# A change to a kernel

A Trainium2 kernel in raw Bass. Each change is traced through the code before it is run; then its result is given, and at the end why.

## The inputs

From the reference program:

~~~python
kernel_name = 'mk_metaformer_d1_conv_nchw512_r4_dc0041'
~~~

The reference program's inputs, by name, type and shape:

~~~text
x: float32 [16, 128, 28, 28]
L0_conv_dw_w: float32 [128, 1, 3, 3]
L0_conv_dw_b: float32 [128]
L0_conv_bn1_g: float32 [128]
L0_conv_bn1_b: float32 [128]
L0_conv_bn1_m: float32 [128]
L0_conv_bn1_v: float32 [128]
L0_conv_pw_w: float32 [128, 128, 1, 1]
L0_conv_pw_b: float32 [128]
L0_conv_bn2_g: float32 [128]
L0_conv_bn2_b: float32 [128]
L0_conv_bn2_m: float32 [128]
L0_conv_bn2_v: float32 [128]
L0_ffn_Wr: float32 [128, 8]
L0_ffn_W1: float32 [8, 128, 512]
L0_ffn_b1: float32 [8, 512]
L0_ffn_W2: float32 [8, 512, 128]
L0_ffn_b2: float32 [8, 128]
~~~

## The kernel

This version passes the check below. Parts that the changes do not touch are left out, as marked.

~~~python
from contextlib import ExitStack
import concourse.bass as bass
from concourse import mybir
ALU = mybir.AluOpType
ACT = mybir.ActivationFunctionType
AX_X = mybir.AxisListType.X
F32 = mybir.dt.float32
F16 = mybir.dt.float16
I32 = mybir.dt.int32
U32 = mybir.dt.uint32
ds = bass.ds
B, C, H, W = 16, 128, 28, 28
HW = H * W
P = 112
TPI = HW // P
TILES = B * TPI
N = B * HW
E, F, CAP = 8, 512, 1024
SB = CAP // 128
# ... lines 20 to 22 left out
HALF = HW // 2
LINES = H // 2
PW = W + 2
HS = CAP // 2
HC = C // 2
# ... lines 28 to 38 left out
LIMIT = float(CAP - B * OFFSET)
UNROLL = 5
BUFS = 4
ENDS = 4
SECOND = E // 2
# ... lines 44 to 49 stand in the diff
            step(pair, u)
    with eng.Fori(LOOP_FIRST, LOOP_END) as pair:
        for u in range(2):
            step(pair, u)
# ... lines 54 to 59 left out
    img, use = pair * 2 + o, pair + o // 2
    active = not isinstance(pair, int) or 0 <= img < B
    return active, img, o % 2, use
def since(number, first):
    return not isinstance(number, int) or number >= first
def build(nc, x, dw_w, dw_b, bn1_g, bn1_b, bn1_m, bn1_v, pw_w, pw_b, bn2_g, bn2_b, bn2_m, bn2_v,
# ... lines 66 to 70 left out
    with ExitStack() as ctx:
        def sb(name, shape, dt=F32):
            return ctx.enter_context(nc.sbuf_tensor(name, shape, dt))
        def sem(name):
            return ctx.enter_context(nc.semaphore(name))
        def pair_of(name):
            return [sem(f"{name}{q}") for q in range(2)]
# ... lines 78 to 81 left out
        rows_t = rows_dram.rearrange("(p i t) c -> p i t c", p=P, t=TPI)
        y_t = y_dram.rearrange("(p i t) c -> p i t c", p=P, t=TPI)
        psA, psB, psC, psD = (ctx.enter_context(nc.psum_tensor(f"ps{n}", [128, 2, 512], F32)) for n in "ABCD")
# ... lines 85 to 91 stand in the diff
        part_i = sb("part_i", [P, 3], I32)
        tile_col = sb("tile_col", [P, 1])
        slot_row = sb("slot_row", [P, CAP], F16)
        slot_col = sb("slot_col", [128, SB])
# ... lines 96 to 128 left out
        logits = sb("logits", [P, TILES * E])
# ... lines 130 to 135 left out
        mcol = sb("mcol", [128, 1])
# ... lines 137 to 139 left out
        sign_sum = sb("sign_sum", [128, 4], F16)
        same16 = sb("same16", [128, 128], F16)
        half_same = sb("half_same", [128, 128], F16)
# ... lines 143 to 145 left out
        lacking = sb("lacking", [128, 4])
        cnt = sb("cnt", [128, 4], F16)
        tcol = sb("tcol", [128, 4])
# ... lines 149 to 160 stand in the diff
        s_from = sb("s_from", [P, CAP], F16)
        s_to = sb("s_to", [P, CAP], F16)
        s_in = sb("s_in", [P, CAP], F16)
        s_cmp = sb("s_cmp", [128, SB, P])
        s_p = sb("s_p", [128, SB])
        slot_idx = sb("slot_idx", [128, E, SB], U32)
        w1 = sb("w1", [128, 2, F])
        w2 = sb("w2", [128, 2, FT * C])
        picked = sb("picked", [128, 2, SB, ROW])
        picked_in = [picked[:, 0, :, :], picked[:, 1, :, :]] + [
            spare[:, :, :].rearrange("s q n -> s (q n)")[:, 0:SB * ROW].rearrange("s (b r) -> s b r", r=ROW)
# ... lines 172 to 177 left out
        y_sum = sb("y_sum", [128, SB, C])
        gate_e = sb("gate_e", [128, SB])
        gate = sb("gate", [128, SB])
        y_rows = sb("y_rows", [128, 2, SB, C])
# ... lines 182 to 193 left out
        hidden_bank = [psB[:, 0, :], psB[:, 1, :], psC[:, 0, :], psC[:, 1, :]]
        last_logits = psC[0:P, 0, 0:TPI * E].rearrange("p (t e) -> p t e", e=E)
        row_logits = row_tiles[:, TPI, 0:TPI * E].rearrange("p (t e) -> p t e", e=E)
        s_ident, s_avg = sem("ident_ready"), sem("avg_ready")
        s_prm, s_w = sem("params_loaded"), sem("weights_loaded")
        s_cz, s_const = sem("eps_ready"), sem("consts_ready")
        s_setup, s_tiny, s_bnv, s_bns, s_wps, s_wsb = (sem(n) for n in (
            "setup_ready", "setup_math", "bn_var", "bn_std", "weights_turned", "weights_ready"))
        s_xin, s_xres = pair_of("x_in_loaded"), pair_of("x_res_loaded")
        s_t1, s_m1, s_std1, s_n1 = (sem(n) for n in ("ln_tokens", "ln_stats", "ln_std", "ln_normed"))
        s_ma, s_mb, s_mom, s_inv, s_sc = (sem(n) for n in ("sums_ready", "squares_ready", "moments", "inverses", "scales"))
        s_t2, s_pad, s_conv, s_taken, s_tap, s_h1, s_sg1, s_kp1, s_wm = (sem(n) for n in (
            "ln_channels", "padded", "conv_sums", "conv_taken", "taps_added", "act1_ready", "act1_signs", "keep1_ready", "pw_masked_ready"))
        s_pw, s_h2, s_sg2, s_kp2, s_x1 = (sem(n) for n in (
# ... lines 208 to 210 left out
        s_t3, s_m3, s_std3, s_n3, s_rl = (sem(n) for n in (
            "row_tokens", "row_stats", "row_std", "rows_taken", "row_logits"))
        s_rows = pair_of("rows_stored")
        s_yz, s_lz = sem("y_zeroed"), sem("late_y_zeroed")
        s_yf = [sem(f"first_y_loaded{k}") for k in range(B)]
        s_fd, s_fk = sem("first_y_turned"), sem("first_y_added")
# ... lines 217 to 224 stand in the diff
        s_pt, s_ptc, s_l1, s_gelu, s_l2, s_yb, s_yr = (sem(n) for n in (
            "picked_turned", "picked_T_ready", "hidden_sums", "hidden_ready", "out_sums", "out_biased", "out_rows"))
        s_b2 = sem("b2_loaded")
        s_ge, s_gt = sem("gate_exp"), sem("gate_ready")
        s_yl = [sem(f"late_y_loaded{k}") for k in range(B)]
        s_fo = [sem(f"out_stored{k}") for k in range(ENDS)]
        s_ft, s_fa = sem("final_turned"), sem("final_added")
        s_tapn, s_sdi, s_pd, s_odd, s_sgn = (sem(n) for n in (
            "inner_taps", "search_inner", "slot_count", "odd_dist_ready", "signs_summed"))
        s_bits, s_nest, s_fit, s_end = (sem(n) for n in ("next_bits", "nested_ready", "fitting_ready", "search_end"))
        s_pool, s_act, s_pe = sem("pool_past_waits"), sem("act_past_waits"), sem("pe_past_waits")
        s_pn = sem("picked_normed")
        s_need, s_landed = sem("blocks_needed"), sem("last_blocks_landed")
        s_blk = [sem(f"last_block_scattered{b}") for b in range(SB)]
# ... lines 239 to 245 stand in the diff
                sp.dma_start(x_in[:, q:q + 1, :], x_d[:, ds(img, 1), :]).then_inc(s_xin[q], 16)
            load_x(0, 0)
            for n, src in enumerate((bn1_g, bn1_b, bn1_m, bn1_v, bn2_g, bn2_b, bn2_m, bn2_v, dw_b, pw_b)):
                sp.dma_start(prm[:, n:n + 1], src.rearrange("(c a) -> c a", a=1)).then_inc(s_prm, 16)
            taps_d = dw_w.rearrange("c a h w -> c (a h w)")
            sp.dma_start(taps_w[:, :], taps_d).then_inc(s_prm, 16)
            sp.dma_start(taps_turned[0:HC, :], taps_d[HC:C, :]).then_inc(s_prm, 16)
            sp.dma_start(taps_turned[HC:C, :], taps_d[0:HC, :]).then_inc(s_prm, 16)
            load_x(1, 1)
            def store_rows(img, q):
                sp.wait_ge(s_rl, img + 1)
                sp.dma_start(rows_t[:, ds(img, 1), :, :].rearrange("p i t c -> p (i t) c"),
                             rows[:, q, :].rearrange("p (t c) -> p t c", c=ROW)).then_inc(s_rows[q], 16)
            def step(pair, u):
# ... lines 260 to 263 left out
                if on:
                    sp.wait_ge(s_pad, img * 2 + 2)
                    for to, of in ((0, HC), (HC, 0)):
                        sp.dma_start(x_turned[to:to + HC, q, :], x_pad[of:of + HC, q, LINES * PW:LINES * PW + LOWER])\
# ... lines 268 to 277 left out
                if on:
                    if since(img, 2):
                        sp.wait_ge(s_x1, img - 1)
                    sp.dma_start(x_res[:, q:q + 1, :], x_d[:, ds(img, 1), :]).then_inc(s_xres[q], 16)
                    if isinstance(img, int) and img == 0:
                        sp.wait_ge(s_const, 1)
                    sp.dma_start(y_t[:, ds(img, 1), :, :].rearrange("p i t c -> p (i t) c"),
                                 zero_rows.rearrange("p (t c) -> p t c", c=C)).then_inc(s_yz, 16)
            steps(sp, step)
            for img in range(B - 3, B):
                store_rows(img, img % 2)
            def load_w(e, q):
                sp.dma_start(w1[:, q:q + 1, :], w1_d[:, ds(e, 1), :]).then_inc(s_w1[q], 16)
                sp.dma_start(w2[:, q, :].rearrange("p (t d) -> p t d", d=C),
                             w2_d[:, ds(e, 1), :, :].rearrange("p e t d -> p (e t) d")).then_inc(s_w2[q], 16)
            load_w(0, 0)
            sp.dma_start(b2_rows[:, :, :], b2.rearrange("(a e) d -> a e d", a=1).to_broadcast([128, E, C])).then_inc(s_b2, 16)
            load_w(1, 1)
            for img in range(B):
                sp.dma_start(late_t[:, ds(img, 1), :, :].rearrange("p i t c -> p (i t) c"),
                             zero_rows.rearrange("p (t c) -> p t c", c=C)).then_inc(s_lz, 16)
            def load_first(img):
                sp.dma_start(sums_in[img].rearrange("p (t c) -> p t c", c=C),
                             y_t[:, ds(img, 1), :, :].rearrange("p i t c -> p (i t) c")).then_inc(s_yf[img], 16)
            for e in range(2, E - 1):
                sp.wait_ge(s_l2, (e - 1) * 2)
# ... lines 304 to 310 stand in the diff
            for img in range(B):
                load_first(img)
            sp.wait_ge(s_l2, (E - 2) * 2)
            load_w(E - 1, (E - 1) % 2)
            sp.wait_ge(s_sca[0], 16 * SB * E // 2)
            sp.wait_ge(s_sca[1], 16 * SB * (E // 2 - 1))
            sp.wait_ge(s_need, 2)
            def load_late(img):
                sp.wait_ge(s_fd, 2 * img + 2)
                at = LAST_TILES + img
                sp.wait_ge(s_landed, sp.value_load(need[at:at + 1, 0:1], min_val=1, max_val=SB))
                sp.dma_start(sums_in[img].rearrange("p (t c) -> p t c", c=C),
                             late_t[:, ds(img, 1), :, :].rearrange("p i t c -> p (i t) c")).then_inc(s_yl[img], 16)
            for img in range(B):
                load_late(img)
                if img >= B - STORED_BY_SP:
                    stored = img - (B - STORED_BY_SP)
                    sp.wait_ge(s_fa, stored + 1)
                    sp.dma_start(out_d[:, ds(stored, 1), :], o_img[stored % ENDS]).then_inc(s_fo[stored % ENDS], 16)
            sp.wait_ge(s_landed, SB)
            for k in range(ENDS):
                sp.wait_ge(s_fo[k], 16 * B // ENDS)
# ... lines 333 to 335 left out
        def _(pool):
# ... lines 337 to 340 left out
            nc.gpsimd.affine_select(out=ident[:, :], in_=ident[:, :], compare_op=ALU.not_equal, fill=1.0,
# ... lines 342 to 356 left out
            nc.gpsimd.iota(slot_row[:, :], pattern=[[1, CAP]], base=0, channel_multiplier=0,
                           allow_small_or_imprecise_dtypes=True)
            nc.gpsimd.iota(slot_col[:, :], pattern=[[128, SB]], base=0, channel_multiplier=1,
                           allow_small_or_imprecise_dtypes=True).then_inc(s_const, 1)
            def gather(e, half):
                k = e % BUFS
# ... lines 363 to 371 stand in the diff
                    ).then_inc(s_gat[half][k], 16)
            def scatter(e):
                q = e % 2
                if e == SECOND:
                    pool.wait_ge(s_lz, 16 * B)
                elif e >= 1:
                    pool.wait_ge(s_sca[1 - q], (e + 1) // 2 * (16 * SB))
                if e == SECOND + 1:
                    pool.wait_ge(s_sca[q], SECOND // 2 * (16 * SB))
                sums = y_dram if e < SECOND else late_dram
                for b in range(SB):
# ... lines 383 to 385 left out
                    at = bass.IndirectOffsetOnAxis(ap=slot_idx[:, e, b:b + 1], axis=0)
                    if e == E - 1:
                        nc.gpsimd.indirect_dma_start(out=sums, out_offset=at, in_=y_rows[:, q, b, :],
                                                     in_offset=None, compute_op=ALU.add).then_inc(s_blk[b], 16)
                    elif e in (0, SECOND):
                        nc.gpsimd.indirect_dma_start(out=sums, out_offset=at, in_=y_rows[:, q, b, :],
                                                     in_offset=None).then_inc(s_sca[q], 16)
# ... lines 393 to 398 stand in the diff
            for e in range(3):
                gather(e, 0)
                gather(e, 1)
# ... lines 402 to 419 left out
        def _(act):
# ... lines 421 to 432 left out
            def step(pair, u):
# ... lines 434 to 441 left out
                if on1:
                    nc.scalar.activation(ln_sm[:, 4, :], ln_sm[:, 3, :], ACT.Sqrt, bias=eps_c[0:P, :],
                                         scale=1.0 / C).then_inc(s_std1, 1)
                if on6:
                    nc.scalar.activation(row_sm[:, 4, :], row_sm[:, 3, :], ACT.Sqrt, bias=eps_t[0:P, :],
                                         scale=1.0 / C).then_inc(s_std3, 1)
# ... lines 448 to 459 left out
                if on1:
# ... lines 461 to 463 left out
                    for tiles in BANK_TILES:
                        for t in tiles:
                            ins = nc.scalar.activation(ln_tok[:, q1, t * C:(t + 1) * C], ln_tiles[:, t, :], ACT.Identity,
# ... lines 467 to 505 left out
            nc.scalar.activation(row_sm[:, 4, :], row_sm[:, 3, :], ACT.Sqrt, bias=eps_t[0:P, :],
                                 scale=1.0 / C).then_inc(s_std3, 1)
            copy_rows(LAST_BUT_ONE, LAST_BUT_ONE % 2, LAST_BUT_ONE // 2)
            act.wait_ge(s_mom, B + 4)
            nc.scalar.activation(sm[:, 4, :], sm[:, 3, :], ACT.Sqrt, bias=eps_t[0:P, :],
                                 scale=1.0 / C).then_inc(s_std3, 1)
            act.wait_ge(s_lg, 1)
            copy_rows(LAST, LAST % 2, LAST // 2, last_logits)
            def count_signs(r, last=False):
                act.wait_ge(s_cand, r + 1)
                for column, lo in ((3, 0),) if last else ((3, 0), (2, HALF)):
                    value = 0 if last else column
                    ins = nc.scalar.activation(signs[:, lo:HW] if column == 3 else signs2[:, :], odd_dist[:, lo:HW].bitcast(F32),
                                               ACT.Sign, bias=cand[:, value:value + 1].bitcast(F32), scale=-1.0,
                                               accum_out=sign_sum[:, column:column + 1])
                ins.then_inc(s_sgn, 1)
            def take_logits(a):
                act.wait_ge(s_ltt, a + 1)
                nc.scalar.activation(logits_T[:, a * 4 * P:(a + 1) * 4 * P], psD[0:P, a, 0:4 * P],
                                     ACT.Copy).then_inc(s_ltc, 1)
            nc.scalar.activation(warm[:, 0:1], eps_c[:, :], ACT.Exp)
            act.wait_ge(s_odd, 1)
            for k in range(UNROLL):
# ... lines 529 to 534 stand in the diff
            with act.Fori(1, (ROUNDS - 1) // UNROLL) as turn:
                for k in range(UNROLL):
                    count_signs(turn * UNROLL + k)
            count_signs(ROUNDS - 1, True)
            def take_turned(e, h):
                act.wait_ge(s_pt, e * 2 + h + 1)
                nc.scalar.activation(picked_T[:, h * HS:(h + 1) * HS], psA[:, h, :], ACT.Copy).then_inc(s_ptc, 1)
            def gate_exps(e):
                for h in range(2):
                    act.wait_ge(s_gat[h][e % BUFS], e // BUFS * (8 * SB) + 8 * SB)
# ... lines 545 to 547 left out
                nc.scalar.activation(gate_e[:, :], picked_in[e % BUFS][:, :, C + e:C + e + 1].rearrange("s b a -> s (b a)"),
                                     ACT.Exp, bias=neg_max[:, ds(e, 1)]).then_inc(s_ge, 1)
            def last_gate_exps(h):
                e = E - 1
                act.wait_ge(s_gat[h][e % BUFS], e // BUFS * (8 * SB) + 8 * SB)
# ... lines 553 to 566 left out
            def expert(e):
# ... lines 568 to 588 left out
                elif e < E - 2:
                    for h in range(2):
                        take_turned(e + 1, h)
# ... lines 592 to 598 stand in the diff
            for b in range(SB):
                act.wait_ge(s_blk[b], 16)
                act.sem_inc(s_landed, 1)
            for img in range(STORED_BY_SP, B):
                act.wait_ge(s_fa, img + 1)
                act.dma_start(out_d[:, ds(img, 1), :], o_img[img % ENDS]).then_inc(s_fo[img % ENDS], 16)
        @block.tensor
        def _(pe):
            pe.wait_ge(s_ident, 1)
            def turn_weights():
                pe.wait_ge(s_avg, 1)
                pe.wait_ge(s_w, 48)
                nc.tensor.transpose(psD[:, 0, 0:128], pw_raw[:, :], ident[:, :])
                nc.tensor.transpose(psD[:, 0, 128:128 + E * FT], b1_raw[:, :], ident[0:E * FT, 0:E * FT])
                nc.tensor.matmul(psD[:, 0, 384:384 + E], avg[:, :], wr_raw[:, :], start=True, stop=True).then_inc(s_wps, 1)
            def conv_taps(img, q, use):
# ... lines 615 to 621 left out
                for n in range(PE_TAPS):
                    dy, dx = TAPS[n]
                    for half, weights, lines in ((0, tap_diag, x_pad_v), (1, tap_turned, x_turned_v)):
                        for row in range(2):
                            of = slice(row * HC, row * HC + HC)
                            col = row if half == 0 else 1 - row
                            ins = nc.tensor.matmul(psC[col * HC:col * HC + HC, half, 0:HALF].rearrange("c (h w) -> c h w", w=W),
# ... lines 629 to 631 left out
            def step(pair, u):
# ... lines 633 to 636 left out
                if on:
# ... lines 638 to 641 left out
                    for a, tiles in enumerate(BANK_TILES):
                        pe.wait_ge(s_n1, img * 2 + a + 1)
                        for t in tiles:
                            ins = nc.tensor.transpose(psB[:, a, (t % 4) * P:(t % 4 + 1) * P],
# ... lines 646 to 659 left out
                if on:
                    pe.wait_ge(s_xin[q], use * 16 + 16)
                    for a, tiles in enumerate(BANK_TILES):
                        if since(img, 1):
                            pe.wait_ge(s_n1, img * 2 + a - 1)
                        for t in tiles:
                            ins = nc.tensor.transpose(ln_tiles[:, t, :], x_in[:, q, t * P:(t + 1) * P], ident[:, :])
# ... lines 667 to 676 left out
            def turn_rows(img, q, logits_to=row_logits):
                pe.wait_ge(s_x1, img + 1)
                for t in range(TPI):
                    ins = nc.tensor.transpose(row_tiles[:, t, :], x1[:, q, t * P:(t + 1) * P], ident[:, :])
                    if t == BANK_TILES[0][-1]:
                        ins.then_inc(s_t3, 1)
                if isinstance(img, int) and img == LAST:
                    ins.then_inc(s_lx, 1)
                for t in range(TPI):
                    ins = nc.tensor.matmul(logits_to[:, t, :], x1[:, q, t * P:(t + 1) * P], wr_c[:, :],
                                           start=True, stop=True)
                ins.then_inc(s_t3, 1)
            steps(pe, step)
# ... lines 690 to 696 left out
            for t in range(TPI):
                ins = nc.tensor.transpose(psA[:, t // 4, (t % 4) * P:(t % 4 + 1) * P], by_tile[:, t, :], ident[0:P, 0:P])
            ins.then_inc(s_sp, 1)
            pe.wait_ge(s_sd, 1)
            nc.tensor.transpose(psB[0:1, 0, 0:128], bmax[:, 0:1], ident[:, :]).then_inc(s_sp, 1)
            pe.wait_ge(s_sd, 2)
            nc.tensor.transpose(psB[:, 0, 128:129], mrow[:, 2, :], ident[0:1, 0:1]).then_inc(s_sp, 1)
            pe.wait_ge(s_n3, B)
            by_expert = logits[:, :].rearrange("p (k e) -> p e k", e=E)
            for a in range(2):
# ... lines 707 to 712 stand in the diff
                pe.wait_ge(s_cnt, r + 1)
                nc.tensor.matmul(psA[:, 0, 0:4], same16[:, :], cnt[:, :], start=False, stop=True).then_inc(s_tot, 1)
            with pe.Fori(0, (ROUNDS - 1) // UNROLL) as turn:
                for k in range(UNROLL):
                    totals(turn * UNROLL + k)
# ... lines 718 to 742 stand in the diff
                pe.wait_ge(s_pn, e * 2 + h + 1)
                for b in range(4):
                    ins = nc.tensor.transpose(psA[:, h, b * 128:(b + 1) * 128], picked_in[e % BUFS][:, h * 4 + b, 0:C], ident[:, :])
                ins.then_inc(s_pt, 1)
# ... lines 747 to 753 stand in the diff
                pe.wait_ge(s_ptc, e * 2 + h + 1)
                for f in some:
                    if h == 1:
# ... lines 757 to 762 left out
                    nc.tensor.matmul(hidden_bank[f], w1[:, q, f * 128:(f + 1) * 128], picked_T[:, h * HS:(h + 1) * HS],
# ... lines 764 to 766 left out
            def down(e, q, h):
                first = isinstance(e, int) and e in (0, E - 1) and h == 0
                pe.wait_ge(s_gelu, e * (2 * FT) + FT if first else e * (2 * FT) + (FT + 3 + h))
                for b in range(4):
                    lo = h * HS + b * 128
                    for f in range(FT):
                        ins = nc.tensor.matmul((psA if first else psC)[:, h, b * C:(b + 1) * C], hid[:, f, lo:lo + 128],
# ... lines 774 to 783 stand in the diff
                hidden(0, 0, 0, {2: slot_ranks})
                turn_picked(0, 1)
                hidden(0, 0, 1, {}, range(2))
# ... lines 787 to 791 left out
                slot_ranks(3)
                for h in range(2):
                    turn_picked(1, h)
            def expert(e, q, use, ahead, another):
                pe.wait_ge(s_w1[q], use * 16 + 16)
                for h in range(2):
                    slot_work = ({2: first_ties}, {1: slot_ranks})[h] if ahead else {}
# ... lines 799 to 805 left out
            def turn_first(img):
                region = fold_regions[img % 2]
                pe.wait_ge(s_yf[img], 16)
                for a, tiles in enumerate(BANK_TILES):
                    if img >= 2:
                        pe.wait_ge(s_fk, img * 2 + a - 3)
                    for t in tiles:
                        ins = nc.tensor.transpose(region[:, a, (t % 4) * P:(t % 4 + 1) * P],
                                                  sums_in[img][:, t * C:(t + 1) * C], ident[0:P, 0:P])
# ... lines 815 to 821 stand in the diff
                pe.wait_ge(s_fk, 2 * FOLD_SPOTS[0].stop)
                hidden(e, q, 0, {})
                pe.wait_ge(s_w2[q], use * 16 + 16)
# ... lines 825 to 841 left out
            for img in range(B):
# ... lines 843 to 845 left out
                for t in range(TPI):
                    ins = nc.tensor.transpose(end_regions[img % ENDS][:, t // 4, (t % 4) * P:(t % 4 + 1) * P],
# ... lines 848 to 850 left out
        def _(dve):
            def stats(img):
                for a, tiles in enumerate(BANK_TILES):
                    dve.wait_ge(s_t1, img * 2 + a + 1)
                    for t in tiles:
                        ins = nc.vector.bn_stats(st[:, t, :], ln_tiles[:, t, :])
                ins.then_inc(s_m1, 1)
            def row_stats(img, q):
                dve.wait_ge(s_n3, img + 1)
                for t in range(TPI):
                    ins = nc.vector.bn_stats(st[:, TPI + t, :], rows_v[:, q, t, 0:C])
# ... lines 862 to 896 left out
            def first_tap(img, q, h):
# ... lines 898 to 900 left out
                ins = tap(q, 0, h, True).then_inc(s_taken, 1)
# ... lines 902 to 1010 left out
            def last_rows():
                third, second, last = LAST - 2, LAST_BUT_ONE, LAST
                number = B + 2
# ... lines 1014 to 1025 left out
                for t in BANK_TILES[1]:
                    ins = nc.vector.bn_stats(st[:, TPI + t, :], row_tiles[:, t, :])
# ... lines 1028 to 1060 left out
            nc.vector.tensor_scalar(dist[:, 4 * P:HW], lb, mcol[:, :], -1.0, ALU.subtract, ALU.mult).then_inc(s_sd, 1)
            dve.wait_ge(s_sd, 3)
            nc.vector.tensor_scalar(odd_dist[:, :], dist[:, :].bitcast(I32), 1, None, ALU.bitwise_or).then_inc(s_odd, 1)
            def count(column, value, n, offset):
                return nc.vector.tensor_scalar(junk[:, column, 0:n], dist[:, 0:n], value.bitcast(F32), -offset, ALU.is_lt, ALU.add,
                                               accum_out=cnt[:, column:column + 1])
            sums = psA[:, 0, 0:4]
            def search_round(r):
# ... lines 1069 to 1072 left out
                nc.vector.tensor_tensor(nested[:, :, :], cand[:, :].unsqueeze(1).to_broadcast([128, 4, 4]),
                                        round_bits[:, :].unsqueeze(2).to_broadcast([128, 4, 4]), ALU.bitwise_or).then_inc(s_nest, 1)
                dve.wait_ge(s_nest, r + 1)
                dve.wait_ge(s_tot, r + 1)
                nc.vector.scalar_tensor_tensor(fitting[:, :, :], sums.unsqueeze(1).to_broadcast([128, 4, 4]), LIMIT,
                                               nested[:, :, :].bitcast(F32), ALU.is_lt, ALU.mult).then_inc(s_fit, 1)
                nc.vector.tensor_scalar(round_bits[:, :], round_bits[:, :], 2, None, ALU.logical_shift_right).then_inc(s_bits, 1)
                dve.wait_ge(s_fit, r + 1)
                nc.vector.reduce_max(cand[:, :].bitcast(F32), fitting[:, :, :], AX_X).then_inc(s_cand, 1)
            with dve.Fori(0, (ROUNDS - 1) // UNROLL) as turn:
                for k in range(UNROLL):
# ... lines 1084 to 1090 stand in the diff
            nc.vector.scalar_tensor_tensor(fitting[:, 0, 0:1], psA[:, 0, 1:2], LIMIT, cand[:, 2:3].bitcast(F32),
                                           ALU.is_lt, ALU.mult).then_inc(s_end, 1)
            dve.wait_ge(s_end, 1)
            nc.vector.scalar_tensor_tensor(lacking[:, 0:1], lacking[:, 1:2], 0.0, lacking[:, 3:4], ALU.is_le, ALU.mult)\
                .then_inc(s_end, 1)
            dve.wait_ge(s_end, 2)
# ... lines 1097 to 1156 stand in the diff
                for b in range(4 * h, 4 * h + 4):
                    row = picked_in[k][:, b, :]
# ... lines 1159 to 1169 stand in the diff
            norm_picked(0, 1)
            slots_c(2)
            slots_d(2)
            def bias_out(e, h):
                dve.wait_ge(s_l2, e * 2 + h + 1)
                sums = psA if isinstance(e, int) and e in (0, E - 1) and h == 0 else psC
                nc.vector.tensor_tensor(y_sum[:, 4 * h:4 * h + 4, :], sums[:, h, :].rearrange("s (b d) -> s b d", d=C),
                                        b2_rows[:, ds(e, 1), :].to_broadcast([128, 4, C]), ALU.add).then_inc(s_yb, 1)
            def weigh(e, q, use, h):
                dve.wait_ge(s_gt, e + 1 + (h if e == E - 1 else 0))
                dve.wait_ge(s_yb, e * 2 + h + 1)
                if since(e, 2):
                    dve.wait_ge(s_sca[q], use * (16 * SB))
                nc.vector.tensor_tensor(y_rows[:, q, 4 * h:4 * h + 4, :], y_sum[:, 4 * h:4 * h + 4, :],
                                        gate[:, 4 * h:4 * h + 4].unsqueeze(2).to_broadcast([128, 4, C]), ALU.mult).then_inc(s_yr, 1)
            def expert(e, q, use, ahead):
# ... lines 1186 to 1188 left out
                if ahead:
                    slots_a(e + 3)
                    slots_b(e + 3)
# ... lines 1192 to 1245 left out
            for img in range(B):
# ... lines 1247 to 1250 left out
                for a, (lo, n) in enumerate(((0, 4 * P), (4 * P, 3 * P))):
                    ins = nc.vector.tensor_tensor(o_img[k][:, 0, lo:lo + n], end_regions[k][:, a, 0:n],
# ... lines 1253 to 1276 left out
~~~

## The check

Each version is built for the chip and then run in the instruction-level simulator with its race detector on. The run must end, and the outputs must be finite and agree with the reference within bounds. A version can fail by a data race, a semaphore race, a deadlock, NaN or inf, wrong values, a read of memory that it has not written, or a refusal by the build. The simulator fills memory that was never written with NaN and refuses most reads of bytes that still belong to an earlier tile.

## Change 1, to the kernel above

~~~diff
--- before.py
+++ after.py
@@ -44,6 +44,16 @@
 FOLD_SPOTS = (range(0, 4), range(4, 10), range(10, B))
 STORED_BY_SP = 8
 LAST_TILES = (TPI - 1) * B
+HALVES = ((0, 4), (4, 8))
+FIRST_PIECES = ((0, 1), (1, 4), (4, 8))
+def pieces(e):
+    return FIRST_PIECES if e == 0 else HALVES
+def pieces_before(e):
+    return sum(len(pieces(k)) for k in range(e))
+def found(e, half):
+    return pieces_before(e) + len(pieces(e)) - 1 + half
+def slot_steps(e):
+    return e * 6 + pieces_before(e)
 def steps(eng, step):
     for pair in range(LOOP_FIRST):
         for u in range(2):
@@ -85,7 +95,7 @@
         ident = sb("ident", [128, 128])
         ones = sb("ones", [128, 128])
         avg = sb("avg", [128, 128])
-        before = sb("before", [P, P])
+        before = sb("before", [P, P], F16)
         same_expert = sb("same_expert", [128, 128])
         mod_i = sb("mod_i", [128, 128], I32)
         tile_row = sb("tile_row", [P, P])
@@ -149,12 +159,11 @@
         bc = sb("bc", [128, 4, E])
         neg_max = sb("neg_max", [128, E])
         logits_T = sb("logits_T", [P, E * P])
-        s_d = sb("s_d", [P, P])
         s_lt = sb("s_lt", [P, P])
         s_eq = sb("s_eq", [P, P])
-        s_run = sb("s_run", [P, 2, P])
+        s_run = sb("s_run", [P, 2, P], F16)
         s_tie = sb("s_tie", [P, P])
-        s_ahead = sb("s_ahead", [P, 2])
+        top = sb("top", [128, E])
         s_edge = sb("s_edge", [P, 2])
         need = sb("need", [P, 1], I32)
         s_abs = sb("s_abs", [P, P + 1], F16)
@@ -217,8 +226,8 @@
         s_sp, s_sd, s_se, s_cand, s_cnt, s_tot, s_rnd = (sem(n) for n in (
             "search_turned", "search_math", "exps_summed", "candidates", "counted", "totals", "rounds"))
         s_ltt, s_ltc = sem("logits_turned"), sem("logits_T_ready")
-        s_tie1, s_pm, s_own, s_g, s_idx = (sem(n) for n in (
-            "ties_before", "slot_math", "tile_ranks_ready", "slot_ranks", "slots_found"))
+        s_dist, s_tie1, s_pm, s_own, s_g, s_idx = (sem(n) for n in (
+            "slot_distances", "ties_before", "slot_math", "tile_ranks_ready", "slot_ranks", "slots_found"))
         s_gat = [[sem(f"rows_gathered_h{h}_{k}") for k in range(BUFS)] for h in range(2)]
         s_sca = pair_of("rows_scattered")
         s_w1, s_w2 = pair_of("w1_loaded"), pair_of("w2_loaded")
@@ -239,7 +248,6 @@
         s_lg, s_lx = sem("last_logits"), sem("last_rows_turned")
         ctx.enter_context(nc.allow_low_precision(reason="a partition's counts are whole numbers up to HW: fp16 holds them exactly"))
         block = ctx.enter_context(nc.Block())
-        PM = 10
         @block.sync
         def _(sp):
             def load_x(img, q):
@@ -304,7 +312,7 @@
                 load_w(e, e % 2)
             for q in range(2):
                 sp.wait_ge(s_sca[q], 16 * SB * SECOND // 2)
-            sp.wait_ge(s_idx, 2 * E)
+            sp.wait_ge(s_idx, pieces_before(E))
             for q in range(2):
                 sp.wait_ge(s_rows[q], 16 * B // 2)
                 sp.wait_ge(s_x1c[q], 16 * B // 2)
@@ -363,9 +371,11 @@
                 if e >= BUFS and half == 0:
                     pool.wait_ge(s_pt, (e - BUFS) * 2 + 2)
                     pool.wait_ge(s_ge, e - BUFS + 1)
-                pool.wait_ge(s_idx, e * 2 + (half + 1))
+                pool.wait_ge(s_idx, pieces_before(e) + 1 if e == 0 and half == 0 else found(e, half))
                 pool.sem_inc(s_pool, 1)
                 for b in range(4 * half, 4 * half + 4):
+                    if (e, b) == (0, 1):
+                        pool.wait_ge(s_idx, found(e, half))
                     nc.gpsimd.indirect_dma_start(
                         out=picked_in[k][:, b, :], out_offset=None, in_=rows_dram,
                         in_offset=bass.IndirectOffsetOnAxis(ap=slot_idx[:, e, b:b + 1], axis=0),
@@ -393,6 +403,10 @@
                     else:
                         nc.gpsimd.indirect_dma_start(out=sums, out_offset=at, in_=y_rows[:, q, b, :],
                                                      in_offset=None, compute_op=ALU.add).then_inc(s_sca[q], 16)
+            pool.wait_ge(s_ltc, 3)
+            by_expert = logits_T[:, :].rearrange("p (e k) -> p e k", e=E)
+            nc.gpsimd.tensor_tensor(by_expert, top[0:P, :].unsqueeze(2).to_broadcast([P, E, P]), by_expert, ALU.subtract)\
+                .then_inc(s_dist, 1)
             for q in range(2):
                 pool.wait_ge(s_rows[q], 16 * B // 2)
             pool.wait_ge(s_yz, 16 * B)
@@ -529,6 +543,10 @@
                 count_signs(k)
                 if k < 2:
                     take_logits(k)
+                if k == 3:
+                    act.wait_ge(s_sp, 4)
+                    nc.scalar.activation(neg_max[:, :], psB[:, 0, 256:256 + E], ACT.Copy, scale=-1.0)
+                    nc.scalar.activation(top[:, :], psB[:, 0, 256:256 + E], ACT.Copy).then_inc(s_ltc, 1)
                 if k == 2:
                     act.wait_ge(s_sd, 3)
                     nc.scalar.activation(exps[:, :], dist[:, :], ACT.Exp, scale=-1.0, accum_out=zsum[:, :]).then_inc(s_se, 1)
@@ -592,7 +610,6 @@
                     gate_exps(e + 1)
                     load_gelu()
             load_gelu()
-            act.wait_ge(s_sd, 8)
             act.wait_ge(s_lz, 16 * B)
             for e in range(E):
                 expert(e)
@@ -707,6 +724,10 @@
                 for e in range(4 * a, 4 * a + 4):
                     ins = nc.tensor.transpose(psD[0:P, a, (e % 4) * P:(e % 4 + 1) * P], by_expert[:, e, :], ident[0:P, 0:P])
                 ins.then_inc(s_ltt, 1)
+            def spread(n, column):
+                return nc.tensor.transpose(psB[:, 0, n * 128:(n + 1) * 128], column.to_broadcast([128, 128]), ident[:, :])
+            pe.wait_ge(s_sd, 3)
+            spread(2, mcol[:, :]).then_inc(s_sp, 1)
             def totals(r):
                 pe.wait_ge(s_sgn, r + 1)
                 nc.tensor.matmul(psA[:, 0, 0:4], half_same[:, :], sign_sum[:, :], start=True, stop=False)
@@ -718,25 +739,20 @@
             pe.wait_ge(s_se, 1)
             nc.tensor.matmul(psB[:, 1, 0:1], same_expert[:, :], zsum[:, :], start=True, stop=True).then_inc(s_sp, 1)
             totals(ROUNDS - 1)
-            def spread(n, column):
-                return nc.tensor.transpose(psB[:, 0, n * 128:(n + 1) * 128], column.to_broadcast([128, 128]), ident[:, :])
-            pe.wait_ge(s_sd, 4)
-            spread(2, mcol[:, :])
+            pe.wait_ge(s_sd, 6)
             spread(3, tcol[:, 3:4])
-            pe.wait_ge(s_sd, 6)
             spread(0, tcol[:, 0:1])
             spread(1, tcol[:, 1:2]).then_inc(s_sp, 1)
             def ties(e):
-                pe.wait_ge(s_pm, e * PM + 4)
+                pe.wait_ge(s_pm, slot_steps(e) + 3)
                 nc.tensor.matmul(psD[0:P, 0, 120:122], before[:, :], s_run[:, :, P - 1], start=True, stop=True).then_inc(s_tie1, 1)
             def slot_ranks(e):
-                for b in range(SB):
-                    if b % 4 == 0:
-                        pe.wait_ge(s_own, e * 2 + (b // 4 + 1))
-                    ins = nc.tensor.matmul(psD[:, b // 4, (b % 4) * 128:(b % 4) * 128 + P + 1], s_in[:, b * 128:(b + 1) * 128],
-                                           s_abs[:, :], start=True, stop=True)
-                    if b % 4 == 3:
-                        ins.then_inc(s_g, 1)
+                for number, (lo, hi) in enumerate(pieces(e)):
+                    pe.wait_ge(s_own, pieces_before(e) + number + 1)
+                    for b in range(lo, hi):
+                        ins = nc.tensor.matmul(psD[:, b // 4, (b % 4) * 128:(b % 4) * 128 + P + 1], s_in[:, b * 128:(b + 1) * 128],
+                                               s_abs[:, :], start=True, stop=True)
+                    ins.then_inc(s_g, 1)
             def turn_picked(e, h):
                 if e == 1:
                     pe.wait_ge(s_yb, 1)
@@ -747,7 +763,7 @@
             pe.wait_ge(s_ltc, 2)
             for e in range(2):
                 if e:
-                    pe.wait_ge(s_idx, e * 2)
+                    pe.wait_ge(s_idx, pieces_before(e))
                 ties(e)
                 slot_ranks(e)
             def hidden(e, q, h, after, some=range(FT)):
@@ -774,10 +790,10 @@
                                                w2[:, q, f * C:(f + 1) * C], start=(f == 0), stop=(f == FT - 1))
                 ins.then_inc(s_l2, 1)
             def first_ties(e):
-                pe.wait_ge(s_idx, e * 2)
+                pe.wait_ge(s_idx, pieces_before(e))
                 ties(e)
             def first_expert():
-                pe.wait_ge(s_idx, 4)
+                pe.wait_ge(s_idx, pieces_before(2))
                 ties(2)
                 turn_picked(0, 0)
                 pe.wait_ge(s_w1[0], 16)
@@ -815,7 +831,7 @@
                     ins.then_inc(s_fd, 1)
             def last_expert(e, q, use):
                 pe.wait_ge(s_w1[q], use * 16 + 16)
-                pe.wait_ge(s_idx, E * 2)
+                pe.wait_ge(s_idx, pieces_before(E))
                 for img in FOLD_SPOTS[0]:
                     turn_first(img)
                 turn_picked(e, 0)
@@ -1084,7 +1100,7 @@
                     search_round(turn * UNROLL + k)
             dve.wait_ge(s_cand, ROUNDS)
             count(1, cand[:, 2:3], HW, OFFSET).then_inc(s_cnt, 1)
-            dve.wait_ge(s_sp, 4)
+            dve.wait_ge(s_sp, 5)
             nc.vector.reciprocal(tcol[:, 3:4], psB[:, 1, 0:1]).then_inc(s_sd, 1)
             dve.wait_ge(s_tot, ROUNDS)
             nc.vector.tensor_scalar(lacking[:, 1:4], psA[:, 0, 1:4], -1.0, LIMIT, ALU.mult, ALU.add).then_inc(s_end, 1)
@@ -1097,60 +1113,63 @@
             nc.vector.tensor_tensor(tcol[:, 0:1], fitting[:, 0, 0:1], cand[:, 0:1].bitcast(F32), ALU.max).then_inc(s_sd, 1)
             dve.wait_ge(s_end, 3)
             nc.vector.tensor_tensor(tcol[:, 1:2], lacking[:, 0:1], lacking[:, 1:2], ALU.max).then_inc(s_sd, 1)
-            dve.wait_ge(s_sp, 5)
+            dve.wait_ge(s_sp, 6)
             nc.vector.tensor_copy(bc[:, :, :], psB[:, 0, :].rearrange("p (n k) -> p n k", n=4)[:, :, 0:E]).then_inc(s_sd, 1)
             dve.wait_ge(s_sd, 7)
-            nc.vector.tensor_scalar(neg_max[:, :], bc[:, 2, :], -1.0, None, ALU.mult).then_inc(s_sd, 1)
-            dve.wait_ge(s_ltc, 2)
+            dve.wait_ge(s_dist, 1)
             def col(n, e):
                 return bc[0:P, n, ds(e, 1)]
             def slots_a(e):
-                nc.vector.tensor_scalar(s_d[:, :], logits_T[:, ds(e * P, P)], col(2, e), -1.0, ALU.subtract, ALU.mult)\
-                    .then_inc(s_pm, 1)
-                dve.wait_ge(s_pm, e * PM + 1)
-                nc.vector.tensor_scalar(s_eq[:, :], s_d[:, :], col(0, e), None, ALU.is_equal).then_inc(s_pm, 1)
-                nc.vector.tensor_scalar(s_lt[:, :], s_d[:, :], col(0, e), None, ALU.is_lt).then_inc(s_pm, 1)
-                dve.wait_ge(s_pm, e * PM + 2)
+                distances, steps = logits_T[:, ds(e * P, P)], slot_steps(e)
+                nc.vector.tensor_scalar(s_eq[:, :], distances, col(0, e), None, ALU.is_equal).then_inc(s_pm, 1)
+                nc.vector.tensor_scalar(s_lt[:, :], distances, col(0, e), None, ALU.is_lt).then_inc(s_pm, 1)
+                dve.wait_ge(s_pm, steps + 1)
                 nc.vector.tensor_tensor_scan(s_run[:, 1, :], ones[0:P, 0:P], s_eq[:, :], 0.0, ALU.mult, ALU.add)
-                dve.wait_ge(s_pm, e * PM + 3)
+                dve.wait_ge(s_pm, steps + 2)
                 nc.vector.tensor_tensor_scan(s_run[:, 0, :], ones[0:P, 0:P], s_lt[:, :], 0.0, ALU.mult, ALU.add).then_inc(s_pm, 1)
+            less_ahead, ties_ahead = psD[0:P, 0, 120:121], psD[0:P, 0, 121:122]
             def slots_b(e):
+                steps = slot_steps(e)
                 dve.wait_ge(s_tie1, e + 1)
-                nc.vector.tensor_copy(s_ahead[:, :], psD[0:P, 0, 120:122]).then_inc(s_pm, 1)
-                dve.wait_ge(s_pm, e * PM + 5)
-                nc.vector.tensor_scalar(s_tie[:, :], s_run[:, 1, :], s_ahead[:, 1:2], col(1, e), ALU.add, ALU.min).then_inc(s_pm, 1)
-                nc.vector.tensor_scalar(s_edge[:, 0:1], s_ahead[:, 1:2], col(1, e), s_ahead[:, 0:1], ALU.min, ALU.add).then_inc(s_pm, 1)
-                dve.wait_ge(s_pm, e * PM + 6)
-                nc.vector.scalar_tensor_tensor(s_edge[:, 1:2], s_run[:, 0, P - 1:P], s_ahead[:, 0:1], s_tie[:, P - 1:P],
+                nc.vector.tensor_scalar(s_tie[:, :], s_run[:, 1, :], ties_ahead, col(1, e), ALU.add, ALU.min).then_inc(s_pm, 1)
+                nc.vector.tensor_scalar(s_edge[:, 0:1], ties_ahead, col(1, e), less_ahead, ALU.min, ALU.add).then_inc(s_pm, 1)
+                dve.wait_ge(s_pm, steps + 4)
+                nc.vector.scalar_tensor_tensor(s_edge[:, 1:2], s_run[:, 0, P - 1:P], less_ahead, s_tie[:, P - 1:P],
                                                ALU.add, ALU.add).then_inc(s_pm, 1)
-                nc.vector.scalar_tensor_tensor(s_abs[:, 0:P], s_run[:, 0, :], s_ahead[:, 0:1], s_tie[:, :], ALU.add, ALU.add)
+                nc.vector.scalar_tensor_tensor(s_abs[:, 0:P], s_run[:, 0, :], less_ahead, s_tie[:, :], ALU.add, ALU.add)
             def blocks_needed(e):
                 last = slice(LAST_TILES, P)
-                dve.wait_ge(s_pm, e * PM + 8)
+                dve.wait_ge(s_pm, slot_steps(e) + 6)
                 nc.vector.tensor_scalar(need[last, :], s_edge[last, 1:2], 1.0, 127.0, ALU.max, ALU.add).then_inc(s_need, 1)
                 dve.wait_ge(s_need, 1)
                 nc.vector.tensor_scalar(need[last, :], need[last, :], 7, None, ALU.logical_shift_right).then_inc(s_need, 1)
+            def slots_in(e, number):
+                lo, hi = pieces(e)[number]
+                slots, steps = slice(lo * 128, hi * 128), slot_steps(e)
+                dve.wait_ge(s_pm, steps + 5)
+                nc.vector.tensor_scalar(s_from[:, slots], slot_row[:, slots], s_edge[:, 0:1], None, ALU.is_ge)
+                dve.wait_ge(s_pm, steps + 6)
+                nc.vector.tensor_scalar(s_to[:, slots], slot_row[:, slots], s_edge[:, 1:2], None, ALU.is_lt).then_inc(s_pm, 1)
+                dve.wait_ge(s_pm, steps + 7 + number)
+                nc.vector.tensor_tensor(s_in[:, slots], s_from[:, slots], s_to[:, slots], ALU.mult).then_inc(s_own, 1)
+            def slots_out(e, number):
+                ranks = psD[:, :, :].rearrange("p a (b k) -> p (a b) k", k=128)
+                lo, hi = pieces(e)[number]
+                blocks, done = slice(lo, hi), (pieces_before(e) + number) * 2
+                dve.wait_ge(s_g, pieces_before(e) + number + 1)
+                nc.vector.tensor_tensor(s_cmp[:, blocks, :], ranks[:, blocks, 0:P],
+                                        slot_col[:, blocks].unsqueeze(2).to_broadcast([128, hi - lo, P]), ALU.is_le).then_inc(s_pd, 1)
+                dve.wait_ge(s_pd, done + 1)
+                nc.vector.reduce_sum(s_p[:, blocks], s_cmp[:, blocks, :], AX_X).then_inc(s_pd, 1)
+                dve.wait_ge(s_pd, done + 2)
+                nc.vector.scalar_tensor_tensor(slot_idx[:, e, blocks], s_p[:, blocks], float(TILES), ranks[:, blocks, P],
+                                               ALU.mult, ALU.add).then_inc(s_idx, 1)
             def slots_c(e):
-                for h in range(2):
-                    slots = slice(h * HS, h * HS + HS)
-                    dve.wait_ge(s_pm, e * PM + 7)
-                    nc.vector.tensor_scalar(s_from[:, slots], slot_row[:, slots], s_edge[:, 0:1], None, ALU.is_ge)
-                    dve.wait_ge(s_pm, e * PM + 8)
-                    nc.vector.tensor_scalar(s_to[:, slots], slot_row[:, slots], s_edge[:, 1:2], None, ALU.is_lt).then_inc(s_pm, 1)
-                    dve.wait_ge(s_pm, e * PM + 9 + h)
-                    nc.vector.tensor_tensor(s_in[:, slots], s_from[:, slots], s_to[:, slots], ALU.mult).then_inc(s_own, 1)
+                for number in range(len(pieces(e))):
+                    slots_in(e, number)
             def slots_d(e):
-                ranks = psD[:, :, :].rearrange("p a (b k) -> p (a b) k", k=128)
-                for h in range(2):
-                    blocks = slice(4 * h, 4 * h + 4)
-                    dve.wait_ge(s_g, e * 2 + h + 1)
-                    nc.vector.tensor_tensor(s_cmp[:, blocks, :], ranks[:, blocks, 0:P],
-                                            slot_col[:, blocks].unsqueeze(2).to_broadcast([128, 4, P]), ALU.is_le).then_inc(s_pd, 1)
-                    dve.wait_ge(s_pd, e * 4 + 2 * h + 1)
-                    nc.vector.reduce_sum(s_p[:, blocks], s_cmp[:, blocks, :], AX_X).then_inc(s_pd, 1)
-                    dve.wait_ge(s_pd, e * 4 + 2 * h + 2)
-                    nc.vector.scalar_tensor_tensor(slot_idx[:, e, blocks], s_p[:, blocks], float(TILES), ranks[:, blocks, P],
-                                                   ALU.mult, ALU.add).then_inc(s_idx, 1)
+                for number in range(len(pieces(e))):
+                    slots_out(e, number)
             def norm_picked(e, h):
                 k = e % BUFS
                 dve.wait_ge(s_gat[h][k], e // BUFS * (8 * SB) + 8 * SB)
@@ -1159,11 +1178,18 @@
                     ins = nc.vector.tensor_scalar(row[:, 0:C], row[:, 0:C], row[:, INV:INV + 1], row[:, SHIFT:SHIFT + 1],
                                                   ALU.mult, ALU.add)
                 ins.then_inc(s_pn, 1)
-            for e in range(2):
-                slots_a(e)
-                slots_b(e)
-                slots_c(e)
-                slots_d(e)
+            slots_a(0)
+            slots_b(0)
+            slots_in(0, 0)
+            slots_in(0, 1)
+            slots_out(0, 0)
+            slots_in(0, 2)
+            slots_out(0, 1)
+            slots_out(0, 2)
+            slots_a(1)
+            slots_b(1)
+            slots_c(1)
+            slots_d(1)
             norm_picked(0, 0)
             slots_a(2)
             slots_b(2)
~~~

### Trace

1. The hunks in order.
 - Helpers: `pieces(0)` gives (0,1),(1,4),(4,8); other experts give two halves. `found` and `slot_steps` are semaphore targets.
 - `before` and `s_run` become F16. `s_d` and `s_ahead` go; `top` [128, 8] arrives.
 - Semaphore `s_dist` is added; `PM` goes.
 - SP: the `s_idx` target becomes `pieces_before(E)`.
 - Pool: new gather waits on `s_idx`, and one in-place subtract over `logits_T` that increments `s_dist`.
 - ACT: at `k == 3` it reads psB bank 0 into `neg_max` and `top` and increments `s_ltc`; the `s_sd` 8 wait goes.
 - PE: `spread(2, mcol)` moves ahead of the search; `ties` and `slot_ranks` are recounted by pieces (psD).
 - DVE: `s_sp` targets become 5 and 6; the slot functions use PSUM scalars and pieces; expert 0 is interleaved by hand.

2. `s_sp` count. PE increments: tile transposes 1, bmax 2, mrow 3, `spread(2...)` 4, the `same_expert` matmul 5, `spread(1...)` 6. ACT waits for 4, DVE for 5 before reading psB bank 1 and 6 before `bc`. All three match.

3. Can the early spread deadlock? PE waits `s_sd` 3, which comes from the DVE `dist` instruction before the search. ACT at k=3 waits `s_sp` 4, which PE increments before `totals(0)`. The ACT `count_signs(3)` needs only totals 0 to 2. No cycle is visible.

4. psB bank 0 while ACT reads columns 256:264. The next PE write there is `spread(3, ...)`, after `totals(ROUNDS - 1)`, whose `pe.wait_ge(s_sgn, r + 1)` needs a later ACT instruction. ScalarE is strict FIFO, so the reads are over. The zsum matmul uses bank 1. DVE's `bc` copy waits for `s_sp` 6. Ordered.

5. The removed `s_sd` 8 wait on ACT. `neg_max` is now written by ACT. Its reader `gate_exps` waits on `s_gat`, which needs Pool gathers, hence `s_idx`, hence DVE's `dve.wait_ge(s_dist, 1)`, hence Pool's `s_ltc` 3, incremented by the `top` copy behind `neg_max` on the same FIFO. The chain replaces the wait.

6. Pool subtract. `top[0:P,:].unsqueeze(2)` broadcast is [112, 8, 112], the same as `logits_T` viewed as (e k). All operands are SBUF and start at partition 0. `s_ltc` counts two `take_logits` and the `top` copy, 3, so both sources are written. top − logit equals the old (logit − top)·−1, apart from the sign of a zero, which the comparisons ignore. DVE reads `logits_T` after `s_dist` 1. The removed DVE wait on `s_ltc` 2 is covered by this.

7. F16. `s_run` holds counts to 112, exact in fp16; `before` holds the mask for partitions. Both matmul operands are F16, and `allow_low_precision` is entered. The fill of `before` is in lines left out.

8. PSUM scalars in `slots_b`. `s_edge[:, 0:1]` takes one PSUM tensor input (`ties_ahead`) and pointer scalars; the Trainium skill's PSUM page limits a VectorE instruction to one PSUM tensor input and does not count pointer scalars. Both pointers are F32. PE's next psD write waits on `s_own`, incremented by DVE after these reads. That closes.

9. `s_pm` for expert 0: eq 1, lt 2, scan 3, tie 4, edge 5, end edge 6, three `s_to` 7, 8, 9. `slot_steps(1)` = 6+3 = 9. A middle expert, e=4: 24 + 9 = 33, from 9 + 3·8 = 33. Last, e=7: 42+15 = 57 = 9+6·8. The waits +1, +2, +4, +5, +6, +7+number match their writers.

10. `s_idx`: expert 0 gives 1, 2, 3; expert 1 gives 4, 5. Gather(0,0) waits 1, then 2 before b=1 (`found(0,0)` = 0+3−1+0 = 2); half 1 waits 3. Gather(1,·) waits 4 and 5. The total is 3+14 = 17 = `pieces_before(8)`. `s_pd` is 2 per piece in order: 2, 4, 6 for expert 0. The counts hold.

11. Reuse of `s_in`, `s_abs`, `s_run` by expert 1: `slots_out(0, 2)` waits `s_g` 3, after all PE reads of `s_in` and `s_abs`; `slots_b(0)` waited `s_tie1` 1 after the `s_run` read. `ties(1)` waits `s_idx` 3. No hazard there.

12. psD in expert 0 by bank. psD is [128, 2, 512] F32, so index a is one 2 KiB bank; `b // 4` selects it. Blocks 0 to 3 are all in bank 0. Piece (0,1) writes columns 0:113; piece (1,4) writes 128:241, 256:369 and 384:497. These are two different pieces in one bank. Before the change the pieces were the halves, one bank each.
 PE: `pe.wait_ge(s_own, ...+1)`: `s_own` 1 releases b=0 and `s_g` 1; `s_own` 2 releases b=1..3 and `s_g` 2.
 DVE order: `slots_in(0, 0)` makes `s_own` 1; `slots_in(0, 1)` makes `s_own` 2; then `slots_out(0, 0)` waits only `dve.wait_ge(s_g, pieces_before(e) + number + 1)`, that is `s_g` 1.

13. Is DVE's read of `ranks[:, 0:1, 0:P]` ordered with PE's matmuls for b=1..3? PE is released by `s_own` 2, incremented before the read is issued, and waits for nothing after it. DVE waits for `s_g` 1, incremented before those matmuls. Neither direction is ordered. Both span all 128 partitions of bank 0. Bytes are disjoint, but the PSUM page says a TensorE write and a VectorE read in one bank and quadrant collide even at disjoint columns. The final `slot_idx` instruction reads `ranks[:, 0:1, P]` in the same window. The timing also points to overlap: `slots_in(0, 1)` completing starts the three matmuls and the DVE read together, since b=0 was probably finished during `slots_in(0, 1)`.

14. The other pieces: `slots_out(0, 1)` reads bank 0 after `s_g` 2 while PE writes bank 1 for piece 2. `slots_out(0, 2)` reads bank 1 after `s_g` 3, and PE next waits `s_idx` 3. For e ≥ 1, pieces are halves, one bank each. Only the first piece breaks the separation.

15. Weighing: the semaphore counts, the Pool subtract and the PSUM scalars hold up. The one fault is the unordered TensorE write against the VectorE read in psD bank 0 during expert 0, with no line ordering them and near-certain overlap. The values would stay right if only bytes counted, so the remaining chance of a pass lies in a detector that compares bytes and not banks. The forecast is a PSUM bank conflict.

Verdict before the run: it fails with a data race (chance of passing: 22 in 100).

### Result

The version failed with a data race.

~~~text
PsumBankConflict: PSUM bank conflict (core 0): PE WRITE(psD) and the earlier DVE READ(psD) both use PSUM bank 6, partitions 0-31, and nothing orders them: the earlier instruction is DVE instruction #683 and engine PE is only synchronized with DVE instructions through #682.
Prior Instruction I-4859 : DVE TensorTensor wait:S[slot_ranks]>=1 out=[dt.float32@s_cmp_set:[[896, 128], [1, 112]]] in=[dt.float32@psD_set:[[1024, 128], [1, 112]], dt.float32@slot_col_set:[[8, 128], [1, 1], [0, 112]]] op=AluOpType.is_le  update:S[slot_count]++1
Current Instruction I-2990 :  PE Matmult wait:S[tile_ranks_ready]>=2 out=[dt.float32@psD_set+128:[[1024, 128], [1, 113]]] in=[dt.float16@s_abs_set:[[113, 112], [1, 113]], dt.float16@s_in_set+128:[[1024, 112], [1, 128]]] start_tensor_calc=True stop_tensor_calc=True tile_size=(128, 128) tile_position=(0, 0) 
~~~

## Trying a fix

Step 13 found this: DVE #683 is the `is_le` of `slots_out(0, 0)`, PE I-2990 the b=1 matmul released by `s_own` 2 from #682, both in PSUM bank 6. Swapping two DVE calls puts the first piece's reads before `s_own` 2 without another wait.

~~~diff
--- before.py
+++ after.py
@@ -1182,6 +1182,6 @@
             slots_b(0)
             slots_in(0, 0)
+            slots_out(0, 0)
             slots_in(0, 1)
-            slots_out(0, 0)
             slots_in(0, 2)
             slots_out(0, 1)
~~~

All psD reads of `slots_out(0, 0)` now stand before the DVE instruction that raises `s_own` to 2, so the matmuls for b=1 to 3 come after them. `slots_out(0, 0)` needs only `s_own` 1 and `s_g` 1, so no cycle forms, and every `s_pm`, `s_pd` and `s_idx` count keeps its order. The later pieces are separated by bank. The remaining risk is a fault further on, in left-out lines or in later experts, that this one hid. Chance of passing: 86 in 100.

The patched version passed the check.

The run confirms that the reported conflict is gone and that no further fault shows; the patched version was not run on a chip. The swap cures the fault and keeps the three pieces. It gives up DVE's `slots_in(0, 1)` running beside PE's b=0 matmul. Another place to mend is PE: a wait for `s_idx` 1 before the second piece's matmuls, with the DVE order left alone; no run tested it.

## Why change 1 failed

The deciding rule, in the message and on the Trainium skill's PSUM page, is bank and quadrant, not address. Before the change, one `s_g` increment followed all four matmuls of a half, and the next half used the other bank.

A chip would be harmed wherever the two overlap: the page measures `PSUM_COLLISION` and wrong read data for such a pair, here feeding `slot_idx`.

The trace in hindsight. Steps 12 and 13 decided it, and both hold. Recounted: `slot_steps` of 9, 33 and 57, the `s_idx` total of 17, and the `s_sp` targets of 4, 5 and 6 all agree with the code. The patched version keeps the other changes. The message clears step 15's doubt whether the detector compares bytes or banks: the bytes of the reported pair are disjoint, so it compares banks. Step 7 leaves the fill of `before` to left-out lines. In step 13 "probably finished" and in step 15 "near-certain overlap" are guesses about timing; the message shows a missing order, not a measured overlap.

To carry over. When a handoff of PSUM results is split into smaller pieces, check whether two pieces share a bank and quadrant; a semaphore for the first piece does not keep the producer's next matmul out of the bank while that piece is being read.
